# A change to a kernel

A Trainium2 kernel in Tile. Each change is traced through the code before it is run; then its result is given, and at the end why.

## The inputs

From the reference program:

~~~python
kernel_name = 'mk_cond_resid_d1_seqx_r2_696c7f'
~~~

The reference program's inputs, by name, type and shape:

~~~text
x: float32 [4, 1024, 512]
cond_256: float32 [4, 128]
L0_cond_Wq: float32 [512, 512]
L0_cond_Wk: float32 [512, 512]
L0_cond_Wv: float32 [512, 512]
L0_cond_Wo: float32 [512, 512]
L0_cond_g1w: float32 [512, 128]
L0_cond_g1b: float32 [512]
L0_cond_b1w: float32 [512, 128]
L0_cond_b1b: float32 [512]
L0_cond_g2w: float32 [512, 128]
L0_cond_g2b: float32 [512]
L0_cond_b2w: float32 [512, 128]
L0_cond_b2b: float32 [512]
L0_cond_gate_w: float32 [2048, 512]
L0_cond_hid_w: float32 [2048, 512]
L0_cond_out_w: float32 [512, 2048]
~~~

## The kernel

This version passes the check below.

~~~python
import math
from collections import deque
from contextlib import ExitStack
import concourse.bass as bass
import concourse.tile as tile
from concourse import mybir
from concourse.masks import make_identity
from concourse._compat import with_exitstack
F32 = mybir.dt.float32
BF16 = mybir.dt.bfloat16
AF = mybir.ActivationFunctionType
ALU = mybir.AluOpType
AX = mybir.AxisListType
PSUM = bass.MemoryType.PSUM
P = 128
NB = 512
EPS = 1e-6
N_HEADS = 16
@with_exitstack
def tile_cond_transformer_block(
    ctx: ExitStack,
    tc: tile.TileContext,
    x: bass.AP,
    cond_t: bass.AP,
    mod_w: bass.AP,
    mod_b: bass.AP,
    kq_w: bass.AP,
    v_w: bass.AP,
    o_w: bass.AP,
    gh_w: bass.AP,
    out_w: bass.AP,
    out: bass.AP,
):
    nc = tc.nc
    NBLK, _, C, _ = x.shape
    B = cond_t.shape[1]
    D = C * P
    NF = gh_w.shape[0]
    QB = NBLK // B
    L = QB * NB
    KT = L // P
    DH = D // N_HEADS
    HG = P // DH
    FG = 4
    HQ = 256
    QT = HQ // P
    UN = KT // 2
    RAW = 10
    PACE = 1.5
    SCALE = 1.0 / math.sqrt(DH)
    const = ctx.enter_context(tc.tile_pool(name="const", bufs=1))
    sb = ctx.enter_context(tc.tile_pool(name="sb", bufs=1))
    ps_sc = ctx.enter_context(tc.tile_pool(name="ps_sc", bufs=1, space=PSUM))
    ps_av = ctx.enter_context(tc.tile_pool(name="ps_av", bufs=1, space=PSUM))
    ps = ctx.enter_context(tc.tile_pool(name="ps", bufs=2, space=PSUM))
    ps_b = ctx.enter_context(tc.tile_pool(name="ps_b", bufs=1, space=PSUM))
    ident = const.tile([P, P], F32, tag="ident", name="ident")
    make_identity(nc, ident)
    ident_bf = const.tile([P, P], BF16, tag="ident_bf", name="ident_bf")
    make_identity(nc, ident_bf)
    ones_mean = const.tile([P, P], F32, tag="ones_mean", name="ones_mean")
    nc.vector.memset(ones_mean, 1.0 / D)
    ones_sum = const.tile([P, DH], F32, tag="ones_sum", name="ones_sum")
    nc.vector.memset(ones_sum, 1.0)
    eps = const.tile([P, 1], F32, tag="eps", name="eps")
    nc.vector.memset(eps, EPS)
    NP = 3 * HG
    split = [const.tile([P, QT, P], BF16, tag=f"split{i}", name=f"split{i}") for i in range(2)]
    for t in split:
        nc.vector.memset(t, 0.0)
    pick = const.tile([NP, HG], F32, tag="pick", name="pick")
    nc.vector.tensor_reduce(pick, ident[:NP, :NP].rearrange("p (h i) -> p h i", i=3), AX.X, ALU.add)
    select = const.tile([NP, HG, P], BF16, tag="select", name="select")
    nc.vector.tensor_copy(select, pick.unsqueeze(2).to_broadcast([NP, HG, P]))
    mod = const.tile([P, 4 * C, B], F32, tag="mod", name="mod")
    condT = const.tile([P, B], F32, tag="condT", name="condT")
    modb = sb.tile([P, 4 * C], F32, tag="shift", name="modb")
    modw = sb.tile([P, 4 * D], F32, tag="b", name="modw", bufs=2)
    nc.scalar.dma_start(out=condT, in_=cond_t)
    nc.scalar.dma_start(out=modb, in_=mod_b)
    kq_s = {(b, hg): tc.dram_tile([P, 2, L], F32, name=f"kqs{b}_{hg}") for b in range(B) for hg in range(C)}
    v_s = [tc.dram_tile([P, C, KT, P], F32, name=f"vs{b}") for b in range(B)]
    inv_s = {}
    s_w = [tc.dram_tile([P, 4, 2, P], F32, name=f"sw{f}") for f in range(NF)]
    columns = [P]
    def mm(dst, w, moving, start: bool, stop: bool, seeded: bool = False):
        n = columns[0]
        for k in range(0, P, n):
            nc.tensor.matmul(
                dst[k : k + n, :], w[:, k : k + n], moving, start=start, stop=stop, skip_group_check=seeded
            )
    y, wkq, wv, wo, kq, v = {}, {}, {}, {}, {}, {}
    raw, rmax, shift, mT, av, acc, avs, oT = {}, {}, {}, {}, {}, {}, {}, {}
    x2, res, h, fw, ow = {}, {}, {}, {}, {}
    bank_a, bank_b, fifth = {}, {}, {}
    state = {}
    turn = [1]
    spare_bank = [False]
    def bank(name: str):
        if spare_bank[0]:
            spare_bank[0] = False
            return ps_av.tile([P, NB], F32, tag="av", name=name)
        turn[0] += 1
        if "sums" not in state and turn[0] % 3 == 0:
            return ps_b.tile([P, NB], F32, tag="wb", name=name)
        return ps.tile([P, NB], F32, tag="w", name=name)
    def norm_squares(dst, tag: str, k: int):
        sq = [sb.tile([P, NB], F32, tag="t", name=f"sq{tag}_{2 * k + i}", bufs=2) for i in range(2)]
        for i in range(2):
            nc.scalar.activation(sq[i], dst[:, 2 * k + i, :], AF.Square)
        if k == 0:
            state[tag] = sb.tile([P, NB], F32, tag="tot", name=f"tot{tag}", bufs=1)
            nc.vector.tensor_tensor(state[tag], sq[0], sq[1], ALU.add)
        else:
            for t in sq:
                nc.vector.tensor_tensor(state[tag], state[tag], t, ALU.add)
    def norm_root(tag: str):
        pm = ps.tile([P, NB], F32, tag="w", name=f"pm{tag}")
        mm(pm, ones_mean, state[tag], True, True)
        nc.scalar.activation(state[tag], pm, AF.Sqrt, bias=eps)
    def norm_mean(tag: str, inside: bool):
        if inside:
            pm = ps_av.tile([P, NB], F32, tag="av", name=f"pm{tag}")
        else:
            pm = ps.tile([P, NB], F32, tag="w", name=f"pm{tag}")
        mm(pm, ones_mean, state[tag], True, True)
        nc.scalar.copy(state[tag], pm)
    def compact(tag: str, t, rows: int, n: int):
        inv_s[tag] = tc.dram_tile([P // rows, n], F32, name=f"sums{tag}")
        nc.sync.dma_start(out=inv_s[tag], in_=t[0:P:rows, :])
    def take(tag: str):
        src = inv_s.pop(tag)
        few = sb.tile([P, src.shape[0] * src.shape[1] // P], F32, tag="few", name=f"few{tag}", bufs=2)
        nc.sync.dma_start(out=few, in_=src.rearrange("h (p c) -> (h p) c", c=few.shape[1]))
        state["few", tag] = few
    def root(tag: str):
        few = state["few", tag]
        nc.scalar.activation(few, few, AF.Sqrt, bias=eps)
    def invert(tag: str):
        few = state["few", tag]
        nc.vector.reciprocal(few, few)
    def put(tag: str):
        few = state.pop(("few", tag))
        inv_s[tag] = tc.dram_tile(list(few.shape), F32, name=f"invs{tag}")
        nc.sync.dma_start(out=inv_s[tag], in_=few)
    def spread_inverse(tag: str, t, rows: int, n: int):
        src = inv_s.pop(tag).rearrange("(h p) c -> h (p c)", p=rows)
        for h in range(P // rows):
            nc.sync.dma_start(
                out=t[h * rows : (h + 1) * rows, :], in_=src[h : h + 1, :].to_broadcast([rows, n])
            )
    def norm_compact(tag: str):
        compact(tag, state[tag], P, NB)
    def norm_spread(tag: str):
        spread_inverse(tag, state[tag], P, NB)
    def norm_scale(dst, tag: str, c: int):
        nc.vector.tensor_tensor(dst[:, c, :], dst[:, c, :], state[tag], ALU.mult)
    def norm_mod(which: int, b: int, dst, c: int):
        nc.scalar.activation(
            dst[:, c, :],
            dst[:, c, :],
            AF.Identity,
            bias=mod[:, (2 * which + 1) * C + c, b : b + 1],
            scale=mod[:, 2 * which * C + c, b : b + 1],
        )
    def norm_sum(dst, tag: str):
        pm = ps.tile([P, NB], F32, tag="w", name=f"pm{tag}")
        for c in range(C):
            sq = sb.tile([P, NB], F32, tag="h", name=f"sq{tag}_{c}", bufs=7)
            nc.scalar.activation(sq, dst[:, c, :], AF.Square)
            nc.tensor.matmul(pm, ones_mean, sq, start=(c == 0), stop=(c == C - 1))
        inv = sb.tile([P, NB], F32, tag="rmax" if tag == "a0_0" else "tot", name=f"inv{tag}", bufs=1)
        nc.scalar.activation(inv, pm, AF.Sqrt, bias=eps)
        nc.vector.reciprocal(inv, inv)
        state[tag] = inv
    def norm_rest(which: int, b: int, dst, tag: str):
        for c in range(C):
            norm_scale(dst, tag, c)
            norm_mod(which, b, dst, c)
    def load_modw(which: int):
        cols = slice(which * 2 * D, (which + 1) * 2 * D)
        nc.sync.dma_start(out=modw[:, cols], in_=mod_w[:, cols])
    def load_y(b: int, half: int):
        t = sb.tile([P, C, NB], F32, tag="a", name=f"y{b}_{half}", bufs=3)
        for c in range(0, C, 1 if b == 0 else C):
            to = slice(c, c + 1 if b == 0 else C)
            nc.sync.dma_start(out=t[:, to, :], in_=x[b * QB + half][:, to, :])
        y[b, half] = t
    def load_wkq(hg: int):
        t = sb.tile([P, 2, C, P], F32, tag="fw", name=f"wkq{hg}", bufs=3)
        nc.sync.dma_start(out=t, in_=kq_w[hg])
        wkq[hg] = t
    def staging(name: str):
        if "sums" in state:
            return sb.tile([P, NB], F32, tag="ow", name=name, bufs=4)
        return sb.tile([P, NB], F32, tag="h", name=name, bufs=7)
    def project_kq(b: int, hg: int, which: int, half: int):
        pp = bank(f"pkq{b}_{hg}_{which}_{half}")
        for c in range(C):
            mm(pp, wkq[hg][:, which, c, :], y[b, half][:, c, :], c == 0, c == C - 1)
        def evict():
            scale = SCALE if which else 1.0
            if (b, hg) == (0, 0) and (which, half) != (1, 1):
                for i in range(NB // HQ):
                    k = half * NB // HQ + i
                    t = queries_tile(0, i) if which else keys_tile(0, k)
                    nc.scalar.activation(t, pp[:, i * HQ : (i + 1) * HQ], AF.Copy, scale=scale)
                    nc.sync.dma_start(out=kq_s[b, hg][:, which, k * HQ : (k + 1) * HQ], in_=t)
                return
            t = staging(f"st{b}_{hg}_{which}_{half}")
            nc.scalar.activation(t, pp, AF.Copy, scale=scale)
            nc.sync.dma_start(out=kq_s[b, hg][:, which, half * NB : (half + 1) * NB], in_=t)
        return evict
    def project_v(b: int, kt: int):
        half, col = divmod(kt * P, NB)
        pp = bank(f"pv{b}_{kt}")
        for c in range(C):
            mm(pp, y[b, half][:, c, col : col + P], wv[0][:, c, :], c == 0, c == C - 1)
        def evict():
            t = staging(f"sv{b}_{kt}")
            nc.scalar.copy(t, pp)
            nc.sync.dma_start(out=v_s[b][:, :, kt, :], in_=t.rearrange("p (a c) -> p a c", a=C))
        return evict
    def keys_tile(m: int, u: int):
        kq[m, 0, u] = sb.tile([P, 2 * P], F32, tag="keys", name=f"k{m}_{u}", bufs=UN + 1)
        return kq[m, 0, u]
    def queries_tile(m: int, qh: int):
        kq[m, 1, qh] = sb.tile([P, HQ], F32, tag="queries", name=f"q{m}_{qh}", bufs=NB // HQ)
        return kq[m, 1, qh]
    def load_keys(m: int, u: int):
        n, hg = divmod(m, C)
        nc.sync.dma_start(out=keys_tile(m, u), in_=kq_s[n // QB, hg][:, 0, u * 2 * P : (u + 1) * 2 * P])
    def load_queries(m: int, qh: int):
        n, hg = divmod(m, C)
        b, qb = divmod(n, QB)
        q0 = qb * NB + qh * HQ
        nc.sync.dma_start(out=queries_tile(m, qh), in_=kq_s[b, hg][:, 1, q0 : q0 + HQ])
    def load_v(m: int, u: int):
        n, hg = divmod(m, C)
        v[m, u] = sb.tile([P, 2, P], F32, tag="v", name=f"v{m}_{u}", bufs=UN + 1)
        nc.sync.dma_start(out=v[m, u], in_=v_s[n // QB][:, hg, 2 * u : 2 * u + 2, :])
    def scores(r: int):
        j, u = divmod(r, UN)
        m, qh = divmod(j, NB // HQ)
        keys, queries = kq[m, 0, u], kq[m, 1, qh]
        sc = ps_sc.tile([P, HG, 2, HQ], F32, tag="sc", name=f"sc{r}")
        for k in range(2):
            for i in range(HG):
                rows = slice(i * DH, (i + 1) * DH)
                nc.tensor.matmul(
                    sc[:, i, k, :], keys[rows, k * P : (k + 1) * P], queries[rows, :], start=True, stop=True
                )
        state["sc", r] = sc
    def keep(r: int):
        raw[r] = sb.tile([P, 2, HG, HQ], F32, tag="raw", name=f"raw{r}", bufs=RAW)
        nc.scalar.copy(raw[r].rearrange("p k h q -> p h k q"), state.pop(("sc", r)))
    def running_max(r: int, k: int):
        j, u = divmod(r, UN)
        if u:
            nc.vector.tensor_tensor(rmax[j], rmax[j], raw[r][:, k, :, :], ALU.max)
        elif k:
            rmax[j] = sb.tile([P, HG, HQ], F32, tag="rmax", name=f"rmax{j}")
            nc.vector.tensor_tensor(rmax[j], raw[r][:, 0, :, :], raw[r][:, 1, :, :], ALU.max)
    def max_T(j: int):
        pt = ps_sc.tile([P, HQ // P, HG, P], F32, tag="sc", name=f"mt{j}")
        for qt in range(HQ // P):
            for i in range(HG):
                nc.tensor.transpose(pt[:, qt, i, :], rmax[j][:, i, qt * P : (qt + 1) * P], ident)
        state["mt", j] = pt
    def parts(j: int):
        top = sb.tile([P, HQ // P, HG], F32, tag="top", name=f"top{j}")
        nc.vector.tensor_reduce(top, state.pop(("mt", j)), AX.X, ALU.max)
        to = split[j % 2][:, :, :NP].rearrange("p a (h i) -> p a h i", i=3)
        nc.vector.tensor_scalar_mul(to[:, :, :, 0], top, -1.0)
        nc.vector.tensor_tensor(top, top, to[:, :, :, 0], ALU.add)
        nc.vector.tensor_scalar_mul(to[:, :, :, 1], top, -1.0)
        nc.vector.scalar_tensor_tensor(to[:, :, :, 2], top, -1.0, to[:, :, :, 1], ALU.mult, ALU.subtract)
    def parts_T(j: int):
        pt = ps.tile([P, HQ // P, P], BF16, tag="w", name=f"pt{j}")
        for qt in range(HQ // P):
            nc.tensor.transpose(pt[:, qt, :], split[j % 2][:, qt, :], ident_bf)
        mT[j] = sb.tile([NP, HQ], BF16, tag="mT", name=f"mT{j}", bufs=2)
        nc.scalar.copy(mT[j], pt[:NP, :, :].rearrange("p a b -> p (a b)"))
    def spread(j: int, k: int):
        if k == 0:
            shift[j] = sb.tile([P, HG, HQ], F32, tag="shift", name=f"shift{j}")
        pp = ps.tile([P, 2, HQ], F32, tag="w", name=f"sp{j}_{k}")
        for i in range(2):
            nc.tensor.matmul(pp[:, i, :], select[:, k + i, :], mT[j], start=True, stop=True)
        nc.scalar.copy(shift[j][:, k : k + 2, :], pp)
    def shifted(r: int, heads: slice = slice(0, HG)):
        t = raw[r][:, :, heads, :]
        s = shift[r // UN][:, heads, :]
        nc.vector.tensor_tensor(t, t, s.unsqueeze(1).to_broadcast(list(t.shape)), ALU.add)
    def exponential(r: int):
        nc.scalar.activation(raw[r], raw[r], AF.Exp)
    def weighted(r: int):
        j, u = divmod(r, UN)
        m = j // (NB // HQ)
        if u == 0:
            av[j] = ps_av.tile([P, HQ], F32, tag="av", name=f"av{j}")
        for k in range(2):
            kt = 2 * u + k
            for i in range(HG):
                nc.tensor.matmul(
                    av[j][i * DH : (i + 1) * DH, :],
                    v[m, u][:, k, i * DH : (i + 1) * DH],
                    raw[r][:, k, i, :],
                    start=(kt == 0),
                    stop=(kt == KT - 1),
                )
    def accumulate(r: int):
        j, u = divmod(r, UN)
        if u == 0:
            acc[j] = raw[r]
        else:
            nc.gpsimd.dma_start(
                out=acc[j].rearrange("p k h q -> p (k h q)"),
                in_=raw[r].rearrange("p k h q -> p (k h q)"),
                accum_op=ALU.add,
            )
    def fold_sum(j: int):
        t = acc[j]
        nc.vector.tensor_tensor(t[:, 0, :, :], t[:, 0, :, :], t[:, 1, :, :], ALU.add)
    def take_av(j: int):
        avs[j] = sb.tile([P, HQ], F32, tag="avs", name=f"avs{j}", bufs=2)
        nc.scalar.copy(avs[j], av.pop(j))
    def sums(j: int):
        total = ps.tile([P, HQ], F32, tag="w", name=f"sum{j}")
        a = acc.pop(j)
        for i in range(HG):
            nc.tensor.matmul(total[i * DH : (i + 1) * DH, :], ones_sum, a[:, 0, i, :], start=True, stop=True)
        state["sum", j] = total
    def sums_out(j: int):
        state["total", j] = sb.tile([P, HQ], F32, tag="total", name=f"total{j}", bufs=2)
        nc.scalar.copy(state["total", j], state.pop(("sum", j)))
    def inverse(j: int):
        nc.vector.reciprocal(state["total", j], state["total", j])
    def normalize(j: int):
        m, qh = divmod(j, NB // HQ)
        n, hg = divmod(m, C)
        total = state.pop(("total", j))
        if (n, hg) not in oT:
            oT[n, hg] = sb.tile([P, NB], F32, tag=f"oT{hg}", name=f"oT{m}")
        nc.vector.tensor_tensor(oT[n, hg][:, qh * HQ : (qh + 1) * HQ], avs.pop(j), total, ALU.mult)
    def load_res(n: int):
        res[n] = sb.tile([P, C, NB], F32, tag="b", name=f"res{n}", bufs=2)
        nc.sync.dma_start(out=res[n], in_=x[n])
    def load_wo(n: int, d: int):
        wo[n, d] = sb.tile([P, C, P], F32, tag="ow", name=f"wo{n}_{d}", bufs=4)
        nc.sync.dma_start(out=wo[n, d], in_=o_w[d])
    def project_out(n: int, d: int):
        if d == 0:
            x2[n] = sb.tile([P, C, NB], F32, tag="a", name=f"x2_{n}", bufs=3)
        pp = bank(f"po{n}_{d}")
        for c in range(C):
            mm(pp, wo[n, d][:, c, :], oT[n, c], c == 0, c == C - 1)
        def evict():
            nc.vector.tensor_tensor(x2[n][:, d, :], pp, res[n][:, d, :], ALU.add)
            if n == NBLK - 1:
                nc.vector.tensor_tensor(res[n][:, d, :], res[n][:, d, :], x2[n][:, d, :], ALU.add)
        return evict
    def add_res(n: int):
        nc.gpsimd.dma_start(
            out=res[n].rearrange("p c q -> p (c q)"),
            in_=x2[n].rearrange("p c q -> p (c q)"),
            accum_op=ALU.add,
        )
    def weight_sums(f: int, step: int):
        if step == 0:
            for i in range(2):
                state["gh", f, i] = sb.tile([P, 2, 2, P], F32, tag="h", name=f"gh{f}_{i}", bufs=7)
                nc.sync.dma_start(out=state["gh", f, i], in_=gh_w[f][:, 2 * i : 2 * i + 2])
        else:
            (a11, a12), (a22, a21) = (
                (t[:, 0], t[:, 1]) for t in (state.pop(("gh", f, i)) for i in range(2))
            )
            o = [sb.tile([P, 2, 2, P], F32, tag="h", name=f"s{f}_{i}", bufs=7) for i in range(2)]
            nc.vector.tensor_tensor(o[0][:, 0], a21, a22, ALU.add)
            nc.vector.tensor_tensor(o[0][:, 1], o[0][:, 0], a11, ALU.subtract)
            nc.vector.tensor_tensor(o[1][:, 0], a11, a21, ALU.subtract)
            nc.vector.tensor_tensor(o[1][:, 1], a12, o[0][:, 1], ALU.subtract)
            for i in range(2):
                nc.sync.dma_start(out=s_w[f][:, 2 * i : 2 * i + 2], in_=o[i])
    def tokens(n: int):
        return [x2[n][:, k : k + 2, i * HQ : (i + 1) * HQ] for k in (0, 2) for i in range(2)]
    def token_sums(n: int, i: int):
        b11, b12, b21, b22 = tokens(n)
        if "sums" not in state:
            state["sums"] = sb.tile([P, 4, 2, HQ], F32, tag="a", name="sums", bufs=3)
        t = state["sums"]
        if i == 0:
            nc.vector.tensor_tensor(t[:, 0], b12, b11, ALU.subtract)
        elif i == 1:
            nc.vector.tensor_tensor(t[:, 1], b22, t[:, 0], ALU.subtract)
        elif i == 2:
            nc.vector.tensor_tensor(b12, b22, b12, ALU.subtract)
        else:
            nc.vector.tensor_tensor(t[:, 2], b21, t[:, 1], ALU.subtract)
    def load_f(p: int):
        f = p % NF
        fw[p, 0] = sb.tile([P, 3, 2, P], F32, tag="fa", name=f"fa{p}", bufs=3)
        nc.sync.dma_start(out=fw[p, 0], in_=gh_w[f][:, 0:3])
        fw[p, 1] = sb.tile([P, 4, 2, P], F32, tag="fw", name=f"fw{p}", bufs=3)
        nc.sync.dma_start(out=fw[p, 1], in_=s_w[f])
    def product(dst, w, moving, start: bool = False):
        for k in range(2):
            mm(dst, w[:, k, :], moving[:, k, :], start and k == 0, k == 1, True)
    LEFT, RIGHT = slice(0, HQ), slice(HQ, NB)
    def pair_15(p: int):
        b11 = tokens(p // NF)[0]
        a = bank_a[p] = ps.tile([P, NB], F32, tag="w", name=f"pa{p}")
        product(a[:, LEFT], fw[p, 0][:, 0], b11, True)
        product(a[:, RIGHT], fw[p, 1][:, 0], state["sums"][:, 0])
    def take_5(p: int):
        fifth[p] = sb.tile([P, HQ], F32, tag="p5", name=f"p5_{p}", bufs=2)
        nc.scalar.copy(fifth[p], bank_a[p][:, RIGHT])
    def add_15(p: int):
        a = bank_a[p]
        nc.vector.tensor_tensor(a[:, RIGHT], a[:, LEFT], fifth[p], ALU.add)
    def pair_26(p: int):
        a = bank_a[p]
        product(a[:, LEFT], fw[p, 0][:, 1], tokens(p // NF)[2])
        product(a[:, RIGHT], fw[p, 1][:, 1], state["sums"][:, 1])
    def copy_156(p: int):
        if "b" not in state:
            state["b"] = ps_b.tile([P, NB], F32, tag="wb", name="pb")
            nc.tensor.matmul(
                state["b"], select[:, 0, :], select.rearrange("p h c -> p (h c)"), start=True, stop=True
            )
        bank_b[p] = state["b"]
        nc.scalar.copy(bank_b[p][:, RIGHT], bank_a[p][:, RIGHT])
    def pair_7(p: int):
        product(bank_b[p][:, RIGHT], fw[p, 1][:, 2], tokens(p // NF)[1])
    def sub_5(p: int):
        b = bank_b[p]
        nc.vector.tensor_tensor(b[:, LEFT], b[:, RIGHT], fifth.pop(p), ALU.subtract)
    def pair_3(p: int):
        product(bank_a[p][:, RIGHT], fw[p, 1][:, 3], tokens(p // NF)[3])
    def pair_4(p: int):
        product(bank_b[p][:, LEFT], fw[p, 0][:, 2], state["sums"][:, 2])
    def gate_tanh(p: int):
        state["t", p] = sb.tile([P, NB], F32, tag="t", name=f"t{p}", bufs=2)
        nc.scalar.activation(state["t", p], bank_a[p], AF.Tanh, scale=0.5)
    def gate(p: int):
        h[p] = sb.tile([P, NB], F32, tag="h", name=f"h{p}", bufs=7)
        nc.vector.scalar_tensor_tensor(h[p], state.pop(("t", p)), 1.0, bank_a.pop(p), ALU.add, ALU.mult)
    def hidden(p: int):
        nc.vector.tensor_tensor(h[p], bank_b.pop(p), h[p], ALU.mult)
    def load_ow(q: int):
        ow[q] = sb.tile([P, FG, P], F32, tag="ow", name=f"ow{q}", bufs=4)
        nc.sync.dma_start(out=ow[q], in_=out_w[q // C % (NF // FG), q % C])
    def contract(q: int, pp, passes):
        for k in passes:
            mm(pp, ow[q][:, k, :], h[q // C * FG + k], k == 0, k == FG - 1)
    def take_contract(q: int, pp):
        n, d = q // NF, q % C
        r = res[n][:, d, :]
        nc.vector.scalar_tensor_tensor(r, pp, 0.5, r, ALU.mult, ALU.add)
        if q // C % (NF // FG) == NF // FG - 1:
            nc.sync.dma_start(out=out[n][:, d, :], in_=r)
    NR = NBLK * C * (NB // HQ) * UN
    GB = C * (NB // HQ)
    BS = GB * UN
    MS = BS // C
    pinned = {}
    first = deque()
    queue = deque()
    amid = {}
    halfway = {}
    ended = {}
    def pin(g, fn, *a):
        pinned.setdefault(g, []).append((fn, a))
    def between(g, fn, *a):
        halfway.setdefault(g, []).append((fn, a))
    def after(g, fn, *a):
        ended.setdefault(g, []).append((fn, a))
    def chains_of(b: int, half: int):
        todo = []
        for hg in range(C):
            todo.append(((load_wkq, (hg,)), project_kq, (b, hg, 0, half)))
            todo.append((None, project_kq, (b, hg, 1, half)))
        for kt in range(half * KT // 2, (half + 1) * KT // 2):
            todo.append((None, project_v, (b, kt)))
        return todo
    def enqueue(g: int, load, fn, a):
        queue.append((g, load, fn, a))
    for kt in range(KT // 2, KT):
        enqueue(0, None, project_v, (0, kt))
    for hg in range(1, C):
        enqueue(0, (load_wkq, (hg,)), project_kq, (0, hg, 0, 0))
        enqueue(0, None, project_kq, (0, hg, 0, 1))
        enqueue(0, None, project_kq, (0, hg, 1, 0))
    for hg in range(C):
        enqueue(0, (load_wkq, (hg,)), project_kq, (0, hg, 1, 1))
    for b in range(1, B):
        for half in range(QB):
            s = math.ceil((len(queue) + 1) / PACE)
            s4 = s - 4 - (s - 6) % UN
            tag = f"a{b}_{half}"
            pin(max(s4 - 7, 0), load_y, b, half)
            for k in range(2):
                after(s4 - 5 + k, lambda b=b, half=half, tag=tag, k=k: norm_squares(y[b, half], tag, k))
            between(s4 - 3, norm_root, tag)
            after(s4 - 2, lambda tag=tag: nc.vector.reciprocal(state[tag], state[tag]))
            for c in range(C):
                between(s4, lambda b=b, half=half, tag=tag, c=c: norm_scale(y[b, half], tag, c))
                after(s4 + c // 2, lambda b=b, half=half, c=c: norm_mod(0, b, y[b, half], c))
            for load, fn, a in chains_of(b, half):
                enqueue(s, load, fn, a)
    FS = BS + 28
    for f in range(NF):
        after(3 * f + 4, weight_sums, f, 0)
        after(3 * f + 6, weight_sums, f, 1)
    for n in range(NBLK):
        g0 = (n + 1) * BS
        pin(g0 + 6, load_res, n)
        e = g0 if n == 0 else g0 - 4
        go = e + 13 if n < NBLK - 1 else g0 + 8
        for d in range(C):
            first.append((go, None, project_out, (n, d)))
            pin(go - 3 + (d // 2 * 4 if n else 0), load_wo, n, d)
        if n < NBLK - 1:
            tag = f"f{n}"
            after(e + 16, add_res, n)
            for k in range(2):
                after(e + 15 + k, lambda n=n, tag=tag, k=k: norm_squares(x2[n], tag, k))
            if n == 0:
                between(e + 17, norm_mean, tag, False)
            else:
                amid.setdefault(e + 17, []).append((norm_mean, (tag, True)))
            after(e + 17, norm_compact, tag)
            after(e + 19, take, tag)
            after(e + 20, root, tag)
            after(e + (20 if n == 0 else 21), invert, tag)
            after(e + (21 if n == 0 else 22), put, tag)
            after(e + (22 if n == 0 else 24), norm_spread, tag)
            scales, mods = ((24, 24, 25, 25), (25, 25, 26, 26)) if n == 0 else ((22, 22, 24, 24), (23, 23, 25, 25))
            for c in range(C):
                after(g0 + scales[c], lambda n=n, tag=tag, c=c: norm_scale(x2[n], tag, c))
                between(g0 + mods[c], lambda n=n, c=c: norm_mod(1, n // QB, x2[n], c))
            for i in range(4):
                after(g0 + (26, 26, 27, 28)[i] - (n > 0 and i == 0), token_sums, n, i)
    for m in range(NBLK * C):
        if m:
            for qh in range(NB // HQ):
                pin(m * MS - 2 + UN * qh, load_queries, m, qh)
            for u in range(UN):
                pin(m * MS - 3 + u, load_keys, m, u)
        for u in range(UN):
            pin(m * MS + 3 + u, load_v, m, u)
    loads = deque(load for _, load, _, _ in queue if load is not None)
    def fetch():
        if loads:
            load, a = loads.popleft()
            load(*a)
    def chain(g: int, spare: int = 0):
        q = first if first and first[0][0] <= g else queue
        if not q or (g >= 0 and q[0][0] > g) or (q is queue and len(q) <= spare):
            return None
        _, load, fn, a = q.popleft()
        if load is not None:
            fetch()
        return fn(*a)
    with tc.manual_schedule(
        engines={mybir.EngineType.PE, mybir.EngineType.DVE, mybir.EngineType.Activation, mybir.EngineType.Pool}
    ):
        load_y(0, 0)
        load_modw(0)
        load_wkq(0)
        load_y(0, 1)
        wv[0] = sb.tile([P, C, D], F32, tag="b", name="wv", bufs=2)
        nc.sync.dma_start(out=wv[0], in_=v_w)
        load_modw(1)
        fetch()
        fetch()
        norm_sum(y[0, 0], "a0_0")
        def modulation(k: int):
            pm = ps.tile([P, 4 * C, B], F32, tag="w", name=f"pmod{k}")
            cols = slice(k * 2 * C, (k + 1) * 2 * C)
            for i in range(k * 2 * C, (k + 1) * 2 * C):
                nc.tensor.matmul(pm[:, i, :], modw[:, i * P : (i + 1) * P], condT, start=True, stop=True)
            nc.vector.tensor_tensor(
                mod[:, cols, :], pm[:, cols, :], modb[:, cols].unsqueeze(2).to_broadcast([P, 2 * C, B]), ALU.add
            )
        modulation(0)
        norm_rest(0, 0, y[0, 0], "a0_0")
        evicts = [project_kq(0, 0, which, 0) for which in range(2)]
        norm_sum(y[0, 1], "a0_1")
        for evict in evicts:
            evict()
        norm_rest(0, 0, y[0, 1], "a0_1")
        for kt in range(KT // 2):
            project_v(0, kt)()
            if kt == 0:
                modulation(1)
        project_kq(0, 0, 0, 1)()
        direct = NR // UN - 2
        late = None
        g = 0
        END = NR + 12
        NP_ = NBLK * NF
        def filler(p: int, tail: bool = False):
            q = p - FG
            if q < 0:
                evict = chain(-1)
                return (lambda: None), (lambda: None), evict
            if tail:
                pp = ps_av.tile([P, NB], F32, tag="av", name=f"pc{q}")
            else:
                pp = ps.tile([P, NB], F32, tag="w", name=f"pc{q}")
            if q + 1 < NP_:
                load_ow(q + 1)
            half = FG // 2
            return (
                (lambda: contract(q, pp, range(half))),
                (lambda: contract(q, pp, range(half, FG))),
                (lambda: take_contract(q, pp)),
            )
        def take_sums(j: int):
            if 0 <= j < NR // UN:
                sums(j)
                sums_out(j)
                if j >= direct:
                    inverse(j)
                    normalize(j)
        while g < END:
            kind = g % UN
            r_x, r_v = g - UN - 1, g - UN - 2
            x_on, v_on = 0 <= r_x < NR, 0 <= r_v < NR
            j_m = g // UN - 1
            m_on = 0 <= j_m < NR // UN
            j_s = g // UN - 2
            s_on = 0 <= j_s < NR // UN
            j_n = g // UN - 3
            n_on = 0 <= j_n < NR // UN
            ffn = g >= FS
            p = (g - FS) // 2
            even = g % 2 == 0
            columns[0] = DH
            if kind == 1 and m_on:
                parts_T(j_m)
            if g < NR:
                scores(g)
            if kind == 1 and m_on:
                spread(j_m, 0)
            if kind == 0 and n_on:
                fold_sum(j_n)
            if kind == 1 and j_n == GB + 1:
                normalize(GB)
            if x_on and kind != 1:
                shifted(r_x)
            if late is not None:
                late()
                late = None
            for fn, a in pinned.pop(g, []):
                fn(*a)
            if v_on:
                weighted(r_v)
                accumulate(r_v)
            if kind == 1 and m_on:
                spread(j_m, 2)
                mT.pop(j_m)
                shifted(r_x, slice(0, HG // 2))
                shifted(r_x, slice(HG // 2, HG))
            if g < NR:
                keep(g)
            if kind == 1 and s_on:
                take_av(j_s)
            due = bool(first) and first[0][0] <= g
            if not ffn:
                if x_on:
                    exponential(r_x)
                evict = chain(g, FG)
                if kind == 0:
                    take_sums(j_n)
                if g < NR:
                    running_max(g, 0)
                    running_max(g, 1)
                if kind == 0 and m_on:
                    columns[0] = P
                    max_T(j_m)
                    parts(j_m)
                if evict is not None:
                    evict()
                for fn, a in halfway.pop(g, []):
                    fn(*a)
                if g == FS - 1:
                    columns[0] = DH
                    pair_15(0)
                    take_5(0)
                    add_15(0)
                elif even:
                    late = chain(g, FG)
                if g in (FS - 4, FS - 2):
                    load_f((g - FS + 4) // 2)
            elif even:
                load_f(p + 2)
                pair_26(p)
                copy_156(p)
                if kind == 0:
                    take_sums(j_n)
                if x_on:
                    exponential(r_x)
                if kind == 0 and m_on:
                    max_T(j_m)
                    parts(j_m)
                one, two, evict = filler(p)
                one()
                two()
                if g < NR:
                    running_max(g, 0)
                    running_max(g, 1)
                if evict is not None:
                    evict()
                pair_7(p)
                sub_5(p)
                for fn, a in halfway.pop(g, []):
                    fn(*a)
            else:
                extra = due or len(queue) > FG
                evict = None
                if kind == 3 and extra:
                    evict = chain(g)
                pair_3(p)
                if kind == 3:
                    gate_tanh(p)
                if x_on:
                    exponential(r_x)
                pair_15(p + 1)
                take_5(p + 1)
                for fn, a in amid.pop(g, []):
                    fn(*a)
                if kind == 1:
                    gate_tanh(p)
                    if extra:
                        spare_bank[0] = True
                        evict = chain(g)
                if g < NR:
                    running_max(g, 0)
                if kind == 3 and evict is not None:
                    evict()
                if kind == 3:
                    gate(p)
                if g < NR:
                    running_max(g, 1)
                add_15(p + 1)
                if kind == 1:
                    gate(p)
                    if evict is not None:
                        evict()
                pair_4(p)
                hidden(p)
                if due:
                    chain(g)()
                for fn, a in halfway.pop(g, []):
                    fn(*a)
            if kind == 0 and n_on and j_n < direct and j_n % GB == GB - 1:
                inverse(j_n)
                normalize(j_n)
            if kind == 2 and n_on and j_n < direct and j_n % GB != GB - 1:
                inverse(j_n)
                if j_n != GB:
                    normalize(j_n)
            columns[0] = DH
            for fn, a in ended.pop(g, []):
                fn(*a)
            if g == FS + 2 * FG - 2:
                load_ow(0)
            g += 1
        assert not (pinned or amid or halfway or ended or queue or first)
        n = NBLK - 1
        squares = []
        for c, tag in enumerate(("rmax", "shift", "tot", "oT0")):
            sq = sb.tile([P, NB], F32, tag=tag, name=f"sqf{n}_{c}", bufs=1)
            nc.scalar.activation(sq, x2[n][:, c, :], AF.Square)
            squares.append(sq)
        p0 = (END - FS) // 2
        for p in range(p0, NP_):
            if p + 2 < NP_:
                load_f(p + 2)
            pair_26(p)
            copy_156(p)
            if p == n * NF - 1:
                token_sums(n, 0)
                token_sums(n, 1)
                token_sums(n, 2)
            one, two, evict = filler(p, True)
            one()
            pair_7(p)
            sub_5(p)
            pair_3(p)
            gate_tanh(p)
            gate(p)
            if p + 1 < NP_:
                pair_15(p + 1)
                take_5(p + 1)
                add_15(p + 1)
            pair_4(p)
            hidden(p)
            if p == n * NF - 1:
                token_sums(n, 3)
            two()
            evict()
            if p == p0:
                pm = ps.tile([P, NB], F32, tag="w", name=f"pmf{n}")
                for c in range(C):
                    nc.tensor.matmul(pm, ones_mean, squares[c], start=(c == 0), stop=(c == C - 1))
                inv = sb.tile([P, NB], F32, tag="tot", name=f"invf{n}", bufs=1)
                nc.scalar.activation(inv, pm, AF.Sqrt, bias=eps)
                nc.vector.reciprocal(inv, inv)
                state[f"f{n}"] = inv
            if p == p0 + 1:
                norm_rest(1, n // QB, x2[n], f"f{n}")
        for p in range(NP_, NP_ + FG):
            one, two, evict = filler(p)
            one()
            two()
            evict()
def kernel(**inputs):
    import numpy as np
    import concourse.bacc as bacc
    from concourse.bass_utils import run_bass_kernel_spmd
    given = {k.removeprefix("L0_cond_"): np.asarray(a) for k, a in inputs.items()}
    x = given["x"]
    B, L, D = x.shape
    C = D // P
    NF = given["gate_w"].shape[0] // P
    NBLK = B * L // NB
    norms = ("g1", "b1", "g2", "b2")
    def inputs_first(w):
        return w.reshape(-1, P, C, P).transpose(0, 3, 2, 1)
    gh = np.stack([inputs_first(given["gate_w"]), inputs_first(given["hid_w"])], axis=2)
    arrays = {
        "x": x.reshape(NBLK, NB, C, P).transpose(0, 3, 2, 1),
        "cond_t": given["cond_256"].T,
        "mod_w": np.concatenate([given[f"{n}w"].T for n in norms], axis=1),
        "mod_b": np.concatenate([given[f"{n}b"].reshape(C, P) for n in norms], axis=0).T,
        "kq_w": np.stack([inputs_first(given["Wk"]), inputs_first(given["Wq"])], axis=2),
        "v_w": given["Wv"].reshape(D, C, P).transpose(2, 1, 0),
        "o_w": inputs_first(given["Wo"]),
        "gh_w": gh.reshape(*gh.shape[:2], 4, 2, P)[:, :, [0, 1, 3, 2]],
        "out_w": given["out_w"].reshape(C, P, NF // 4, 4, P).transpose(2, 0, 4, 3, 1),
    }
    arrays = {f"in_{k}": np.ascontiguousarray(a) for k, a in arrays.items()}
    nc = bacc.Bacc("TRN2", target_bir_lowering=False, num_devices=1)
    args = [
        nc.dram_tensor(k, a.shape, mybir.dt.from_np(a.dtype), kind="ExternalInput").ap() for k, a in arrays.items()
    ]
    args.append(nc.dram_tensor("out", arrays["in_x"].shape, F32, kind="ExternalOutput").ap())
    with tile.TileContext(nc) as tc:
        tile_cond_transformer_block(tc, *args)
    got = run_bass_kernel_spmd(nc, [arrays], core_ids=[0]).results[0]["out"]
    return got.transpose(0, 3, 2, 1).reshape(B, L, D)
~~~

## The check

Each version is built for the chip and then run in the instruction-level simulator with its race detector on. The run must end, and the outputs must be finite and agree with the reference within bounds. A version can fail by a data race, a semaphore race, a deadlock, NaN or inf, wrong values, a read of memory that it has not written, or a refusal by the build. The simulator fills memory that was never written with NaN and refuses most reads of bytes that still belong to an earlier tile. Tile gives a tile its slot at its first write; tiles of one tag take their slots in the order in which the code first writes them, while other ready work may be reordered; a deadlock over slots is found when the kernel is built. The race detector takes semaphore waits and drains, with what follows from them, as order. Queue order serves between TensorE's matmuls and transposes, except in the row-tile case below; on another engine it does not order a compute instruction's write after an earlier compute instruction's read, whatever the distance. It also counts as data races, when nothing orders them, two engines on one PSUM bank and 32-partition quadrant, reads included; two matmuls from different row tiles of one tiling mode into one bank and quadrant; and two Pool instructions in which different Q7 cores both read or both write the same 16 partitions, the cores being counted from each operand's start partition. A wait on an engine's compute instruction covers its earlier compute instructions. Most reads of SBUF or PSUM bytes last written under another tensor's name are refused, padding included.

## Change 1, to the kernel above

~~~diff
--- before.py
+++ after.py
@@ -7,7 +7,6 @@
 from concourse.masks import make_identity
 from concourse._compat import with_exitstack
 F32 = mybir.dt.float32
-BF16 = mybir.dt.bfloat16
 AF = mybir.ActivationFunctionType
 ALU = mybir.AluOpType
 AX = mybir.AxisListType
@@ -56,22 +55,12 @@
     ps_b = ctx.enter_context(tc.tile_pool(name="ps_b", bufs=1, space=PSUM))
     ident = const.tile([P, P], F32, tag="ident", name="ident")
     make_identity(nc, ident)
-    ident_bf = const.tile([P, P], BF16, tag="ident_bf", name="ident_bf")
-    make_identity(nc, ident_bf)
     ones_mean = const.tile([P, P], F32, tag="ones_mean", name="ones_mean")
     nc.vector.memset(ones_mean, 1.0 / D)
     ones_sum = const.tile([P, DH], F32, tag="ones_sum", name="ones_sum")
     nc.vector.memset(ones_sum, 1.0)
     eps = const.tile([P, 1], F32, tag="eps", name="eps")
     nc.vector.memset(eps, EPS)
-    NP = 3 * HG
-    split = [const.tile([P, QT, P], BF16, tag=f"split{i}", name=f"split{i}") for i in range(2)]
-    for t in split:
-        nc.vector.memset(t, 0.0)
-    pick = const.tile([NP, HG], F32, tag="pick", name="pick")
-    nc.vector.tensor_reduce(pick, ident[:NP, :NP].rearrange("p (h i) -> p h i", i=3), AX.X, ALU.add)
-    select = const.tile([NP, HG, P], BF16, tag="select", name="select")
-    nc.vector.tensor_copy(select, pick.unsqueeze(2).to_broadcast([NP, HG, P]))
     mod = const.tile([P, 4 * C, B], F32, tag="mod", name="mod")
     condT = const.tile([P, B], F32, tag="condT", name="condT")
     modb = sb.tile([P, 4 * C], F32, tag="shift", name="modb")
@@ -90,7 +79,7 @@
                 dst[k : k + n, :], w[:, k : k + n], moving, start=start, stop=stop, skip_group_check=seeded
             )
     y, wkq, wv, wo, kq, v = {}, {}, {}, {}, {}, {}
-    raw, rmax, shift, mT, av, acc, avs, oT = {}, {}, {}, {}, {}, {}, {}, {}
+    raw, rmax, shift, av, acc, avs, oT = {}, {}, {}, {}, {}, {}, {}
     x2, res, h, fw, ow = {}, {}, {}, {}, {}
     bank_a, bank_b, fifth = {}, {}, {}
     state = {}
@@ -261,37 +250,32 @@
         elif k:
             rmax[j] = sb.tile([P, HG, HQ], F32, tag="rmax", name=f"rmax{j}")
             nc.vector.tensor_tensor(rmax[j], raw[r][:, 0, :, :], raw[r][:, 1, :, :], ALU.max)
-    def max_T(j: int):
-        pt = ps_sc.tile([P, HQ // P, HG, P], F32, tag="sc", name=f"mt{j}")
-        for qt in range(HQ // P):
-            for i in range(HG):
-                nc.tensor.transpose(pt[:, qt, i, :], rmax[j][:, i, qt * P : (qt + 1) * P], ident)
-        state["mt", j] = pt
-    def parts(j: int):
-        top = sb.tile([P, HQ // P, HG], F32, tag="top", name=f"top{j}")
-        nc.vector.tensor_reduce(top, state.pop(("mt", j)), AX.X, ALU.max)
-        to = split[j % 2][:, :, :NP].rearrange("p a (h i) -> p a h i", i=3)
-        nc.vector.tensor_scalar_mul(to[:, :, :, 0], top, -1.0)
-        nc.vector.tensor_tensor(top, top, to[:, :, :, 0], ALU.add)
-        nc.vector.tensor_scalar_mul(to[:, :, :, 1], top, -1.0)
-        nc.vector.scalar_tensor_tensor(to[:, :, :, 2], top, -1.0, to[:, :, :, 1], ALU.mult, ALU.subtract)
-    def parts_T(j: int):
-        pt = ps.tile([P, HQ // P, P], BF16, tag="w", name=f"pt{j}")
-        for qt in range(HQ // P):
-            nc.tensor.transpose(pt[:, qt, :], split[j % 2][:, qt, :], ident_bf)
-        mT[j] = sb.tile([NP, HQ], BF16, tag="mT", name=f"mT{j}", bufs=2)
-        nc.scalar.copy(mT[j], pt[:NP, :, :].rearrange("p a b -> p (a b)"))
-    def spread(j: int, k: int):
-        if k == 0:
-            shift[j] = sb.tile([P, HG, HQ], F32, tag="shift", name=f"shift{j}")
-        pp = ps.tile([P, 2, HQ], F32, tag="w", name=f"sp{j}_{k}")
-        for i in range(2):
-            nc.tensor.matmul(pp[:, i, :], select[:, k + i, :], mT[j], start=True, stop=True)
-        nc.scalar.copy(shift[j][:, k : k + 2, :], pp)
-    def shifted(r: int, heads: slice = slice(0, HG)):
-        t = raw[r][:, :, heads, :]
-        s = shift[r // UN][:, heads, :]
-        nc.vector.tensor_tensor(t, t, s.unsqueeze(1).to_broadcast(list(t.shape)), ALU.add)
+    CHUNKS = HG * HQ // 32
+    def max_blocks(j: int):
+        turned = sb.tile([P, CHUNKS, 32], F32, tag="turned", name=f"turned{j}")
+        nc.vector.transpose(
+            turned.rearrange("p b c -> p (b c)"), rmax[j].rearrange("p h q -> p (h q)")
+        )
+        state["blocks", j] = sb.tile([P, CHUNKS], F32, tag="blocks", name=f"blocks{j}")
+        nc.vector.tensor_reduce(state["blocks", j], turned, AX.X, ALU.max)
+    def spare(g: int):
+        return ps_sc.tile([P, HG, 2, HQ], F32, tag="sc", name=f"spare{g}")
+    def max_T(j: int, banks):
+        pt = banks[:CHUNKS, 1, 0, :P]
+        nc.tensor.matmul(pt, state.pop(("blocks", j)), ident, start=True, stop=True)
+        top = sb.tile([CHUNKS, 32], F32, tag="top", name=f"top{j}")
+        nc.vector.tensor_reduce(top, pt.rearrange("b (a q) -> b q a", a=P // 32), AX.X, ALU.max)
+        state["top", j] = tc.dram_tile([CHUNKS, 32], F32, name=f"tops{j}")
+        nc.sync.dma_start(out=state["top", j], in_=top)
+    def spread(j: int):
+        shift[j] = sb.tile([P, HG, HQ], F32, tag="shift", name=f"shift{j}")
+        src = state.pop(("top", j)).rearrange("(o b) q -> o (b q)", o=1)
+        nc.sync.dma_start(
+            out=shift[j].rearrange("p h q -> p (h q)"), in_=src.to_broadcast([P, HG * HQ])
+        )
+    def shifted(r: int):
+        s = shift[r // UN].unsqueeze(1).to_broadcast(list(raw[r].shape))
+        nc.vector.tensor_tensor(raw[r], raw[r], s, ALU.subtract)
     def exponential(r: int):
         nc.scalar.activation(raw[r], raw[r], AF.Exp)
     def weighted(r: int):
@@ -319,20 +303,20 @@
                 in_=raw[r].rearrange("p k h q -> p (k h q)"),
                 accum_op=ALU.add,
             )
-    def fold_sum(j: int):
-        t = acc[j]
-        nc.vector.tensor_tensor(t[:, 0, :, :], t[:, 0, :, :], t[:, 1, :, :], ALU.add)
     def take_av(j: int):
         avs[j] = sb.tile([P, HQ], F32, tag="avs", name=f"avs{j}", bufs=2)
         nc.scalar.copy(avs[j], av.pop(j))
-    def sums(j: int):
-        total = ps.tile([P, HQ], F32, tag="w", name=f"sum{j}")
+    def sums(j: int, banks):
+        total = banks[:, 0, 0, :]
         a = acc.pop(j)
-        for i in range(HG):
-            nc.tensor.matmul(total[i * DH : (i + 1) * DH, :], ones_sum, a[:, 0, i, :], start=True, stop=True)
+        for k in range(2):
+            for i in range(HG):
+                nc.tensor.matmul(
+                    total[i * DH : (i + 1) * DH, :], ones_sum, a[:, k, i, :], start=(k == 0), stop=(k == 1)
+                )
         state["sum", j] = total
     def sums_out(j: int):
-        state["total", j] = sb.tile([P, HQ], F32, tag="total", name=f"total{j}", bufs=2)
+        state["total", j] = sb.tile([P, HQ], F32, tag="total", name=f"total{j}")
         nc.scalar.copy(state["total", j], state.pop(("sum", j)))
     def inverse(j: int):
         nc.vector.reciprocal(state["total", j], state["total", j])
@@ -425,9 +409,7 @@
     def copy_156(p: int):
         if "b" not in state:
             state["b"] = ps_b.tile([P, NB], F32, tag="wb", name="pb")
-            nc.tensor.matmul(
-                state["b"], select[:, 0, :], select.rearrange("p h c -> p (h c)"), start=True, stop=True
-            )
+            nc.tensor.matmul(state["b"], ones_mean, x2[0][:, 0, :], start=True, stop=True)
         bank_b[p] = state["b"]
         nc.scalar.copy(bank_b[p][:, RIGHT], bank_a[p][:, RIGHT])
     def pair_7(p: int):
@@ -617,9 +599,9 @@
                 (lambda: contract(q, pp, range(half, FG))),
                 (lambda: take_contract(q, pp)),
             )
-        def take_sums(j: int):
+        def take_sums(j: int, banks):
             if 0 <= j < NR // UN:
-                sums(j)
+                sums(j, banks)
                 sums_out(j)
                 if j >= direct:
                     inverse(j)
@@ -638,17 +620,13 @@
             p = (g - FS) // 2
             even = g % 2 == 0
             columns[0] = DH
-            if kind == 1 and m_on:
-                parts_T(j_m)
             if g < NR:
                 scores(g)
-            if kind == 1 and m_on:
-                spread(j_m, 0)
-            if kind == 0 and n_on:
-                fold_sum(j_n)
+            if kind == 0 and m_on:
+                max_blocks(j_m)
             if kind == 1 and j_n == GB + 1:
                 normalize(GB)
-            if x_on and kind != 1:
+            if x_on:
                 shifted(r_x)
             if late is not None:
                 late()
@@ -658,29 +636,25 @@
             if v_on:
                 weighted(r_v)
                 accumulate(r_v)
-            if kind == 1 and m_on:
-                spread(j_m, 2)
-                mT.pop(j_m)
-                shifted(r_x, slice(0, HG // 2))
-                shifted(r_x, slice(HG // 2, HG))
             if g < NR:
                 keep(g)
             if kind == 1 and s_on:
                 take_av(j_s)
+            if kind == 0:
+                banks = spare(g)
             due = bool(first) and first[0][0] <= g
             if not ffn:
                 if x_on:
                     exponential(r_x)
                 evict = chain(g, FG)
                 if kind == 0:
-                    take_sums(j_n)
+                    take_sums(j_n, banks)
+                if kind == 0 and m_on:
+                    max_T(j_m, banks)
+                    spread(j_m)
                 if g < NR:
                     running_max(g, 0)
                     running_max(g, 1)
-                if kind == 0 and m_on:
-                    columns[0] = P
-                    max_T(j_m)
-                    parts(j_m)
                 if evict is not None:
                     evict()
                 for fn, a in halfway.pop(g, []):
@@ -699,12 +673,11 @@
                 pair_26(p)
                 copy_156(p)
                 if kind == 0:
-                    take_sums(j_n)
+                    take_sums(j_n, banks)
+                if kind == 0 and m_on:
+                    max_T(j_m, banks)
                 if x_on:
                     exponential(r_x)
-                if kind == 0 and m_on:
-                    max_T(j_m)
-                    parts(j_m)
                 one, two, evict = filler(p)
                 one()
                 two()
@@ -713,8 +686,8 @@
                     running_max(g, 1)
                 if evict is not None:
                     evict()
-                pair_7(p)
-                sub_5(p)
+                if kind == 0 and m_on:
+                    spread(j_m)
                 for fn, a in halfway.pop(g, []):
                     fn(*a)
             else:
@@ -722,6 +695,8 @@
                 evict = None
                 if kind == 3 and extra:
                     evict = chain(g)
+                pair_7(p)
+                sub_5(p)
                 pair_3(p)
                 if kind == 3:
                     gate_tanh(p)
@@ -755,11 +730,11 @@
                     chain(g)()
                 for fn, a in halfway.pop(g, []):
                     fn(*a)
-            if kind == 0 and n_on and j_n < direct and j_n % GB == GB - 1:
+            if kind == 0 and n_on and j_n < direct:
                 inverse(j_n)
-                normalize(j_n)
+                if j_n % GB == GB - 1:
+                    normalize(j_n)
             if kind == 2 and n_on and j_n < direct and j_n % GB != GB - 1:
-                inverse(j_n)
                 if j_n != GB:
                     normalize(j_n)
             columns[0] = DH
~~~

### Trace

1. The diff, in its order.
 - Constants: `BF16`, `ident_bf`, `split`, `pick`, `select` and `NP` go; so does the dict `mT`.
 - `max_T`/`parts`/`parts_T`/`spread` become `max_blocks` (tags `turned`, `blocks`), `spare` (tag `sc`, four banks), `max_T(j, banks)` (tag `top`, DRAM `tops{j}`) and `spread(j)`, a broadcast DMA into `shift`. `shifted` now subtracts.
 - `fold_sum` goes; `sums` reads both `k` halves and writes `banks[:, 0, 0, :]`. Tag `total` drops from `bufs=2` to the pool's `bufs=1`.
 - `copy_156` seeds `pb` from `ones_mean` and `x2[0]`.
 - Main loop: `max_blocks` at kind 0, `banks = spare(g)`, `pair_7`/`sub_5` moved to the odd step, `inverse` moved from kind 2 to kind 0.

2. Sizes. The tail uses four tags with `enumerate` over c, `tokens` uses k in (0, 2), and `scales` has four entries: C = 4, D = 512, DH = 32, HG = 4, NB//HQ = 2, GB = 8. The two y halves (`half * KT // 2`) give QB = 2, L = 1024, KT = 8, UN = 4. BS = 32, FS = 60. CHUNKS = 4*256/32 = 32.

3. Is the new maximum right? The Trainium skill's VectorE page says that the DVE transpose works on independent 32×32 blocks. So `turned[32a+i, b, c] = rmax[32a+c, 32b+i]`, and the reduce gives `blocks[32a+i, b]`, the maximum over quadrant a for column 32b+i. The matmul with `ident` gives `pt[b, 32a+i]`; the reduce over a gives `top[b, i]`. Flattened (b q), this is the h*256+q order of `shift`. Every partition gets the same shift, so softmax is unchanged. Both matmul operands are fp32 with K = 128, M = 32, N = 128. Correct.

4. PSUM banks of `spare`: `[P, 4, 2, 256]` fp32 is four banks, index i being bank i. `sums` uses bank 0, `max_T` bank 1. ACT reads bank 0 and DVE reads bank 1, so a matmul into bank 1 does not meet ACT's read. `spare(g)` comes after `keep(g)` has read `sc{g}`, and `scores(g+1)` needs the slot only after both readers. `sums` has four groups, one per quadrant, opened at k = 0 and closed at k = 1; zero regions are per bank × quadrant, so no group clears another's bits. At g = 0 the tile `spare0` is never written nor read, so by the slot rule it takes none. Closed.

5. SBUF space. Removed: `ident_bf` 256, `split` 2*512 = 1024, `select` 1024, `pick` at least 16, `mT` 2*512 = 1024, one `total` of 1024: 4368 bytes. Added: `turned` 4096, `blocks` 128, `top` 128-32 = 96: 4320 bytes. The growth is negative.

6. `shift`, one slot. `shifted(4j-1)` runs at g = 4j+4, kind 0, before `spread(j)` in the same step; `shifted(4j)` runs at g = 4j+5. The old `shift` is fully used before the new DMA. `rmax[j]` is read by `max_blocks` at the start of g = 4j+4, before `rmax[j+1]` is first written by `running_max(g, 1)`. Closed.

7. `raw` with ten slots: at `keep(g)` six running tiles (g-5..g) and two accumulators are alive, eight in all. `acc[j]` gets its last addition at g = 4j+9 and is read by `sums` at 4j+12. Closed.

8. Tag `total`, now one slot. Is the old total always consumed before the next `sums_out`? For j_n the write is at g = 4(j_n+3), kind 0.
 - First trip, j = 0: written at g = 12, `inverse(0)` at g = 12, `normalize(0)` at g = 14, kind 2. `total1` is written at g = 16. Fine.
 - j = 7: 7 % 8 == 7, so `normalize(7)` at the end of g = 40. Fine.
 - j = 8: written at g = 44, inverted at g = 44. At g = 46 the line `if j_n != GB:` skips `normalize(8)`. The only other call is `if kind == 1 and j_n == GB + 1: normalize(GB)`, at g = 49.
 - j = 9: `take_sums(9, banks)` at g = 48 calls `sums_out(9)`, whose `nc.scalar.copy` is the first write of `total9`. It needs the one slot, still held by `total8`, whose last reader is the multiply in `normalize(8)` at g = 49.

9. Can that multiply run first on DVE? DVE is in the `tc.manual_schedule` engine set, so its order is the code's. Between them stands the moved `inverse(9)`, from `if kind == 0 and n_on and j_n < direct: inverse(j_n)` at g = 48. It reads `total9`. NR is at least 64 (NBLK = 2), so `direct` is at least 14, and 9 is below it: the line is taken.
 The cycle: the copy into `total9` waits for the release of `total8`; the release waits for `normalize(8)`; that stands behind `inverse(9)` on DVE; `inverse(9)` waits for the copy. Two slots made this harmless earlier, as `total9` took the second. No fourth party can free `total8`.

10. Does another place relieve it? `avs` keeps two slots: `avs8` at g = 41, `avs9` at g = 45, `avs10` at g = 49 after `normalize(8)`. That helps nothing here. `total` has no other user.

11. Remaining places. `pair_7`/`sub_5` keep the same p in the odd step, before `pair_4` writes `LEFT`; `fifth.pop(p)` precedes no needed read, and `take_5(p+1)` has its own key. The `pb` seed reads `x2[0]`, written by `project_out(0, ·)` before g = 60, and covers all 512 columns on all quadrants, so the bits are set as before.

12. Weighing: the maximum, banks, space and other slots close. The slot of `total` at g = 48 makes a certain cycle, independent of timing, and a cycle over slots is found at the build. The forecast is a deadlock.

Verdict before the run: it deadlocks (chance of passing: 3 in 100).

### Result

The version deadlocked.

~~~text
DeadlockException: Deadlock detected!
Tile fa3_4621 (needed by I-4622, InstDMACopy from kernel.py::387) is waiting for a slot of tag 'fa' of pool 'sb' (bufs=3); all of that tag's slots are held by fa0_4218, fa1_4343, fa2_4449.
Tile res1_5235 (needed by I-5236, InstDMACopy from kernel.py::332) is waiting for a slot of tag 'b' of pool 'sb' (bufs=2); all of that tag's slots are held by res0_2875, wv_143.
Tile wkq0_3706 (needed by I-3707, InstDMACopy from kernel.py::180) is waiting for a slot of tag 'fw' of pool 'sb' (bufs=3); all of that tag's slots are held by wkq1_3034, wkq2_3326, wkq3_3603.
Tile v6_1_3881 (needed by I-3882, InstDMACopy from kernel.py::230) is waiting for a slot of tag 'v' of pool 'sb' (bufs=5); all of that tag's slots are held by v5_0_3251, v5_1_3311, v5_2_3399, v5_3_3456, v6_0_3821.
Tile q7_0_4022 (needed by I-4023, InstDMACopy from kernel.py::226) is waiting for a slot of tag 'queries' of pool 'sb' (bufs=2); all of that tag's slots are held by q6_0_3458, q6_1_3752.
Tile k7_1_4024 (needed by I-4025, InstDMACopy from kernel.py::221) is waiting for a slot of tag 'keys' of pool 'sb' (bufs=5); all of that tag's slots are held by k6_0_3401, k6_1_3460, k6_2_3532, k6_3_3588, k7_0_3970.
Tile total9_3630 (needed by I-3631, InstTensorCopy from kernel.py::320) is waiting for a slot of tag 'total' of pool 'sb' (bufs=1); all of that tag's slots are held by total8_3353.
If the tiles on a line above must be live at the same time, raise bufs= for their tag or give some of them another tag.
  line 826, in kernel: with tile.TileContext(nc) as tc:
~~~

## Why change 1 failed

Another version passed the same check. Against the failing version:

~~~diff
--- before.py
+++ after.py
@@ -252,12 +252,15 @@
             nc.vector.tensor_tensor(rmax[j], raw[r][:, 0, :, :], raw[r][:, 1, :, :], ALU.max)
     CHUNKS = HG * HQ // 32
     def max_blocks(j: int):
-        turned = sb.tile([P, CHUNKS, 32], F32, tag="turned", name=f"turned{j}")
-        nc.vector.transpose(
-            turned.rearrange("p b c -> p (b c)"), rmax[j].rearrange("p h q -> p (h q)")
-        )
         state["blocks", j] = sb.tile([P, CHUNKS], F32, tag="blocks", name=f"blocks{j}")
-        nc.vector.tensor_reduce(state["blocks", j], turned, AX.X, ALU.max)
+        half = CHUNKS // 2
+        for i in range(2):
+            turned = sb.tile([P, half, 32], F32, tag="t", name=f"turned{j}_{i}", bufs=2)
+            nc.vector.transpose(
+                turned.rearrange("p b c -> p (b c)"),
+                rmax[j][:, i * HG // 2 : (i + 1) * HG // 2, :].rearrange("p h q -> p (h q)"),
+            )
+            nc.vector.tensor_reduce(state["blocks", j][:, i * half : (i + 1) * half], turned, AX.X, ALU.max)
     def spare(g: int):
         return ps_sc.tile([P, HG, 2, HQ], F32, tag="sc", name=f"spare{g}")
     def max_T(j: int, banks):
@@ -316,7 +319,7 @@
                 )
         state["sum", j] = total
     def sums_out(j: int):
-        state["total", j] = sb.tile([P, HQ], F32, tag="total", name=f"total{j}")
+        state["total", j] = sb.tile([P, HQ], F32, tag="total", name=f"total{j}", bufs=2)
         nc.scalar.copy(state["total", j], state.pop(("sum", j)))
     def inverse(j: int):
         nc.vector.reciprocal(state["total", j], state["total", j])
@@ -640,14 +643,14 @@
                 keep(g)
             if kind == 1 and s_on:
                 take_av(j_s)
-            if kind == 0:
+            if kind == 0 and (m_on or n_on):
                 banks = spare(g)
             due = bool(first) and first[0][0] <= g
             if not ffn:
                 if x_on:
                     exponential(r_x)
                 evict = chain(g, FG)
-                if kind == 0:
+                if kind == 0 and n_on:
                     take_sums(j_n, banks)
                 if kind == 0 and m_on:
                     max_T(j_m, banks)
@@ -672,7 +675,7 @@
                 load_f(p + 2)
                 pair_26(p)
                 copy_156(p)
-                if kind == 0:
+                if kind == 0 and n_on:
                     take_sums(j_n, banks)
                 if kind == 0 and m_on:
                     max_T(j_m, banks)
~~~

The change drops `bufs=2` from tag `total`, and the pool's default is `bufs=1`. With GB = 8, `total8` is written and inverted at g = 44. Its multiply is skipped at g = 46 by `if j_n != GB:` and comes only at g = 49, under `if kind == 1 and j_n == GB + 1: normalize(GB)`. At g = 48, `take_sums(9, banks)` reaches the copy in `sums_out`, the first write of `total9`, which needs the slot that `total8` still holds. The moved `inverse(9)`, at the end of g = 48, stands ahead of `normalize(8)` on DVE, an engine in `tc.manual_schedule`, and reads `total9`. So the copy waits for the multiply, the multiply stands behind the reciprocal, and the reciprocal waits for the copy.

The message names it: `total9_3630`, needed by I-3631, waits while `total8_3353` holds the slot. The other tags listed are likely later work stalled behind this cycle.

The deciding rule, one slot held until its last reader, comes from the code's `bufs` and the message. The repair restores `bufs=2`, which gives `total9` its own slot and cures the cycle.

On a chip. The build stops while the instructions are being ordered, so no program exists and nothing reaches a chip.

The trace in hindsight. Steps 8 and 9 decided it: the first follows the postponed `normalize(8)` to g = 49, the second closes the cycle through `inverse(9)` on DVE. The message names exactly that pair. Recounted: g = 44, 48 and 49, `direct` at least 14, and the byte sums 4368 and 4320 all hold. The passing version keeps the matmul maximum, the shared `sc` tile, the broadcast `spread`, the `pb` seed and the moved `pair_7`, so those doubts are settled for the simulator. The unused `spare0` of step 4 is guarded there by `(m_on or n_on)`, and its `turned` is split onto tag `t`, so the failing version's own form of these two was not run to the end.

To carry over. When a tag loses a slot in a rotating schedule, follow every tile from first write to last read through the exceptional branches, here the postponed `normalize(GB)`, and check whether a fixed engine order puts a reader of the next tile ahead of the reader that frees the slot.
